# A change to a kernel

A Trainium2 kernel in raw Bass. Each change is traced through the code before it is run; then its result is given, and at the end why.

## The inputs

From the reference program:

~~~python
kernel_name = 'mk_gnn_preln_d1_gnn_r16_14283c'
_drawn_inputs = setup_inputs
def setup_inputs(seed: int=0):
    np.random.seed(seed)
    _w = jnp.asarray
    def _rec_inputs():
        import jax
        import jax.numpy as jnp
        _gk = jax.random.key(seed)
        x = -0.000202 + 1 * jax.random.normal(jax.random.fold_in(_gk, 1), (6250, 128), jnp.float32)
        src = jax.random.randint(jax.random.fold_in(_gk, 2), (200000,), 0, 6250, jnp.int32)
        dst = jnp.minimum((6250 * jax.random.uniform(jax.random.fold_in(_gk, 3), (200000,)) ** 2.0).astype(jnp.int32), 99999)
        _o = jnp.argsort(dst, stable=True)
        src = src[_o]
        dst = dst[_o]
        return (x, src, dst)
    x, src, dst = _rec_inputs()
    def _L0_gnn_setup():
        import jax, jax.numpy as jnp
        import numpy as np
        N = 3125
        E = 50000
        DIN = 128
        H = 256
        DOUT = 128
        NEG_SLOPE = 0.01
        def _lin(key, din, dout):
            return jax.random.normal(key, (din, dout), jnp.float32) * (1.0 / np.sqrt(din))
        def _sage_conv(x, src, dst, Wl, bl, Wr):
            agg = jax.ops.segment_max(x[src], dst, num_segments=x.shape[0])
            agg = jnp.where(jnp.isfinite(agg), agg, 0.0)
            return agg @ Wl + bl + x @ Wr
        key = jax.random.key(seed)
        ks = jax.random.split(key, 10)
        return {'x': jax.random.normal(ks[0], (N, DIN), jnp.float32), 'edge_index': jax.random.randint(ks[1], (2, E), 0, N, dtype=jnp.int64), 'Wl1': _lin(ks[2], DIN, H), 'bl1': jnp.zeros((H,), jnp.float32), 'Wr1': _lin(ks[3], DIN, H), 'Wl2': _lin(ks[4], H, H), 'bl2': jnp.zeros((H,), jnp.float32), 'Wr2': _lin(ks[5], H, H), 'Wl3': _lin(ks[6], H, DOUT), 'bl3': jnp.zeros((DOUT,), jnp.float32), 'Wr3': _lin(ks[7], H, DOUT)}
    _L0_gnn_all = _L0_gnn_setup()
    _L0_gnn_in = {k: v for k, v in _L0_gnn_all.items() if k in ('Wl1', 'bl1', 'Wr1', 'Wl2', 'bl2', 'Wr2', 'Wl3', 'bl3', 'Wr3')}
    del _L0_gnn_all
    return {'x': x, 'src': src, 'dst': dst, 'L0_gnn_Wl1': _L0_gnn_in['Wl1'], 'L0_gnn_bl1': _L0_gnn_in['bl1'], 'L0_gnn_Wr1': _L0_gnn_in['Wr1'], 'L0_gnn_Wl2': _L0_gnn_in['Wl2'], 'L0_gnn_bl2': _L0_gnn_in['bl2'], 'L0_gnn_Wr2': _L0_gnn_in['Wr2'], 'L0_gnn_Wl3': _L0_gnn_in['Wl3'], 'L0_gnn_bl3': _L0_gnn_in['bl3'], 'L0_gnn_Wr3': _L0_gnn_in['Wr3']}
def setup_inputs(seed=0):
    import zlib
    import numpy as np
    out = dict(_drawn_inputs(seed))
    spreads = {'L0_gnn_bl1': (0.0, 0.27), 'L0_gnn_bl2': (0.0, 0.1), 'L0_gnn_bl3': (0.0, 0.285)}
    factors = {}
    for name, (base, spread) in spreads.items():
        noise = np.random.default_rng([zlib.crc32(name.encode()), seed]).standard_normal(out[name].shape)
        drawn = base * np.exp(spread * noise) if base else spread * noise
        out[name] = jnp.asarray(drawn.astype(out[name].dtype))
    for name, factor in factors.items():
        out[name] = (out[name] * factor).astype(out[name].dtype)
    return out
~~~

## The kernel

This version passes the check below. Parts that the changes do not touch are left out, as marked.

~~~python
from contextlib import ExitStack
import concourse.bass as bass
from concourse import mybir
ALU = mybir.AluOpType
ACT = mybir.ActivationFunctionType
AXIS = mybir.AxisListType
F32 = mybir.dt.float32
BF16 = mybir.dt.bfloat16
I32 = mybir.dt.int32
U32 = mybir.dt.uint32
P = 128
BLOCKS = 7
BLOCK_COLS = 8
RING_COLS = BLOCKS * BLOCK_COLS
CHAINS = 4
RUNS = CHAINS * P
BANK = 512
GROUPS = RING_COLS // CHAINS
BLOCK_GROUPS = BLOCK_COLS // CHAINS
TURNS = 2 * GROUPS + 1
STORES = 5
CHUNKS = (6, 11, 12, 12, 8)
ACT_TILES = (4, 8, 9, 8, 4)
POOL_TILES = (2, 3, 3, 4)
VARS_AFTER = (4, 8, 6, 3)
RECIPROCAL_AFTER = 4
DMA = 16
LOWEST = -3.4028234663852886e38
TOP_EXPONENT = 0x7F000000
SLOPE = 0.01
EPS = 1e-5
NO_NODE = 1 << 20
TILE_MASK = 0x7FFFFF80
def gnn_program(nc, x, src, dst, weights, out, nodes):
    NODES, F_IN = x.shape
    RUN = src.shape[1]
    edge_dst = dst[1:1 + src.shape[0] * RUN].rearrange("(r j) -> r j", j=RUN)
    dst_seen = bass.AP(dst.tensor, 0, [[RUN, P], [P * RUN, CHAINS], [1, RUN + 2]])
    COLS = CHAINS * RUN
    TILES = NODES // P
    STEPS = -(-COLS // RING_COLS)
    LAST = COLS - (STEPS - 1) * RING_COLS
    HEAD_STEPS = len(CHUNKS)
    FROM = [sum(CHUNKS[:s]) for s in range(HEAD_STEPS + 1)]
    PAIRS = TILES // 2
    END_TILES = -(-nodes // P)
    PAIR_TILES = [min(2, END_TILES - 2 * q) for q in range(PAIRS)]
# ... lines 48 to 52 left out
    F_MAX = max(max(s) for s in shapes)
    KC_MAX = F_MAX // P
    LATE_BLOCK = BLOCKS - 2
    LATE = LAST - LATE_BLOCK * BLOCK_COLS
    EARLY = COLS - LATE
    EARLY_GROUPS, LATE_GROUPS = EARLY // CHAINS, LATE // CHAINS
    NO_EDGES, EARLY_ROWS = 0, 1
    LATE_ROWS = EARLY_ROWS + P * EARLY
    PATCHED = LATE_ROWS + P * LATE
    LOG_ROWS = PATCHED + RUNS
    SIGNED = STEPS * BLOCKS + 1
    assert TILES % 2 == 0 and PAIRS % STORES == 0 and (BLOCKS - 1) * BLOCK_COLS < LAST
    assert LAST % CHAINS == 0 and KC_MAX * RUNS <= 2 * BANK and CHAINS * F_MAX <= 2 * BANK
    def width(b, last):
        return max(0, min(BLOCK_COLS, LAST - b * BLOCK_COLS)) if last else BLOCK_COLS
    def used_blocks(last):
        return [b for b in range(BLOCKS) if width(b, last)]
    OPENING = [CHAINS if b == LATE_BLOCK else width(b, True) for b in range(BLOCKS)]
    LANDED = [DMA * ((STEPS - 1) * BLOCK_COLS + OPENING[b]) for b in range(BLOCKS)]
    STORES_OF = [width(b, False) // CHAINS for b in range(BLOCKS)]
    LOGGED = [DMA * ((STEPS - 1) * STORES_OF[b] + width(b, True) // CHAINS) for b in range(BLOCKS)]
    tables = [nc.dram_tensor(f"features_{l}", (END_TILES * P, s[0]), F32).ap()
              for l, s in enumerate(shapes)]
    widths = sorted({s[0] for s in shapes})
    logs = {w: nc.dram_tensor(f"running_max_log_{w}", (LOG_ROWS, w), F32).ap() for w in widths}
    with ExitStack() as ctx:
        def sb(name, shape, dt=F32):
            return ctx.enter_context(nc.sbuf_tensor(name, shape, dt))
        def ps(name, shape, dt=F32):
            return ctx.enter_context(nc.psum_tensor(name, shape, dt))
        def sem(name):
            return ctx.enter_context(nc.semaphore(name))
# ... lines 85 to 102 left out
        PICK = CHAINS * 2 * P
# ... lines 104 to 119 left out
        part = sb("part", [P, 2])
        ident = sb("ident", [P, P])
        ones = sb("ones", [P, P])
        highest_fall = sb("highest_fall", [P, 1])
# ... lines 124 to 150 left out
        signs = [sb(f"signs{k}", [P, RUN], BF16) for k in range(2)]
        zeros = sb("zeros", [P, 2 * F_MAX])
        empty_row = sb("empty_row", [1, F_MAX])
        own_edges = sb("own_edges", [P, TILES])
# ... lines 155 to 166 left out
        banks = ps("banks", [P, 8, BANK])
        turn_ps = [banks[:, 0, :], banks[:, 6, :], banks[:, 7, :]]
        mm_ps = [banks[:, 1, :], banks[:, 2, :], banks[:, 3, :]]
        sum_ps = banks[:, 3:5, :].rearrange("p b f -> p (b f)")
        restart_ps = banks[:, 5, 0:RING_COLS]
# ... lines 172 to 178 left out
        dst_loaded, src_loaded, weights_loaded = sem("dst_loaded"), sem("src_loaded"), sem("weights_loaded")
# ... lines 180 to 200 left out
        in_turned, in_copied, own_mm, own_done = (
            sem("in_turned"), sem("in_copied"), sem("own_mm"), sem("own_done"))
# ... lines 203 to 212 left out
        BINS = NODES + 1
        SLOTS = BINS + P
        next_row = nc.dram_tensor("sort_next_row", (SLOTS, 1), F32).ap()
        sorted_src = nc.dram_tensor("sorted_src", (P * COLS, 1), I32).ap()
        sorted_dst = nc.dram_tensor("sorted_dst", (P * COLS, 1), I32).ap()
# ... lines 218 to 232 left out
        LAYERS = len(shapes)
        LOADS = 6
        CONSTS = 16 + 2 * CHAINS
        PREP = 21 + 2 * CHAINS
        ENDS = 12
        KEPT = 1 + LATE_GROUPS
        N_WEIGHTS = 3 * LAYERS * DMA
        CHUNKS_TO = [sum(k for k, _ in shapes[:l]) // P for l in range(LAYERS + 1)]
        PER_OUT = PAIRS // STORES * DMA
        FIRSTS = (STEPS - 1) * BLOCKS + sum(width(b, True) > CHAINS for b in range(BLOCKS))
        def log_block(l, step, b, at, columns):
            w = shapes[l][0]
            if isinstance(step, int) and step == STEPS - 1 and b >= LATE_BLOCK:
                late = logs[w][LATE_ROWS:PATCHED, :].rearrange("(p c) f -> p (c f)", p=P)
                at += (b - LATE_BLOCK) * BLOCK_COLS
                return late[:, at * w:(at + columns) * w]
            early = logs[w][EARLY_ROWS:LATE_ROWS, :].rearrange("(p c) f -> p (c f)", p=P)
            return early[:, bass.ds((step * BLOCKS + b) * (BLOCK_COLS * w) + at * w, columns * w)]
        def run_neighbours(runs):
            own_runs = runs.rearrange("(h p) j -> p h j", p=P)
            pairs = [(prev_last[1:P, :], own_runs[0:P - 1, :, RUN - 1]),
                     (prev_last[0:1, 1:CHAINS], own_runs[P - 1:P, 0:CHAINS - 1, RUN - 1]),
                     (next_first[0:P - 1, :], own_runs[1:P, :, 0]),
                     (next_first[P - 1:P, 0:CHAINS - 1], own_runs[0:1, 1:CHAINS, 0])]
            return pairs
        block = ctx.enter_context(nc.Block())
        @block.gpsimd
        def _(pool):
# ... lines 261 to 300 left out
            with pool.If(pool.value_load(unsorted[0:1, 0:1], min_val=0, max_val=1 << 24)):
# ... lines 302 to 312 left out
                with pool.Fori(0, COLS) as g:
                    sort_group(g, True)
                pool.wait_ge(sort_put[1], DMA * COLS)
                pool.wait_ge(sort_put[2], DMA * COLS)
# ... lines 317 to 325 left out
            for l, (w, _n) in enumerate(shapes):
                def open_layer():
                    if l == 0:
                        pool.wait_ge(h0_stored, DMA * HEAD_STEPS)
                        pool.wait_ge(block_scanned, SIGNED * l + 1)
                    else:
                        for b in reversed(range(STORES)):
                            pool.wait_ge(h_stored[b], PER_OUT * l)
                        pool.wait_ge(block_scanned, SIGNED * l + 1)
                        pool.wait_ge(logged[0], LOGGED[0] * l)
                def gather(i, first, last):
                    for b in used_blocks(last):
# ... lines 338 to 344 left out
                        for u in range(width(b, last)):
# ... lines 346 to 350 left out
                            ).then_inc(late_landed if last and b == LATE_BLOCK and u >= CHAINS else landed[b], DMA)
                gather(0, True, False)
                with pool.Fori(1, STEPS - 1) as i:
                    gather(i, False, False)
                gather(STEPS - 1, False, True)
                pool.wait_ge(prep_done, PREP)
                pool.wait_ge(empty_stored, DMA * len(widths))
# ... lines 358 to 374 left out
        def _(dve):
# ... lines 376 to 382 left out
            dve.memset(empty_row[:, :], LOWEST).then_inc(const_done, 1)
            dve.memset(zeros[:, :], 0.0).then_inc(const_done, 1)
            dve.memset(node_bits[:, 0:1], P - 1).then_inc(const_done, 1)
            dve.memset(node_bits[:, 1:2], TILE_MASK).then_inc(const_done, 1)
# ... lines 387 to 389 left out
            dve.wait_ge(const_done, 10)
            dve.tensor_scalar(ident[:, :], lane[:, 0:P], part[:, 0:1], None, ALU.is_equal).then_inc(const_done, 1)
            dve.tensor_scalar(node[:, 0, :], lane[:, 0:TILES], float(P), part[:, 0:1],
                              ALU.mult, ALU.add).then_inc(const_done, 1)
# ... lines 394 to 402 left out
            def statistics(s):
                dve.wait_ge(x_loaded[s], DMA)
                if s:
                    dve.wait_ge(var_done, FROM[s])
                for k in range(CHUNKS[s]):
                    if s and k == RECIPROCAL_AFTER:
                        normalise(s - 1)
                    dve.bn_stats(stats[:, k, :], x_all[:, FROM[s] + k, :]).then_inc(stats_done, 1)
                dve.wait_ge(stats_done, FROM[s + 1])
                for k in range(CHUNKS[s]):
                    dve.bn_aggr(mean_var[:, FROM[s] + k, :], stats[:, k, :]).then_inc(var_done, 1)
            def normalise(s):
                t = slice(FROM[s], FROM[s + 1])
                dve.wait_ge(std_done, s + 1)
                dve.reciprocal(rstd[:, t], std[:, t]).then_inc(norm_ready, 1)
                dve.wait_ge(norm_ready, 2 * s + 1)
                dve.scalar_tensor_tensor(out=shift[:, t], in0=mean_var[:, t, 0], scalar=-1.0,
                                         in1=rstd[:, t], op0=ALU.mult, op1=ALU.mult).then_inc(norm_ready, 1)
# ... lines 421 to 436 left out
            def stage_first():
                dve.tensor_copy(stage[:, 0:BLOCKS - 1, :].rearrange("p b (j h) -> p (b j) h", h=CHAINS),
                                src_runs.rearrange("p (h j) -> p j h", h=CHAINS)[:, 0:(BLOCKS - 1) * BLOCK_GROUPS, :]
                                ).then_inc(first_staged, 1)
            dve.wait_ge(src_loaded, DMA)
            stage_first()
            def restarts():
                dve.tensor_scalar(restart_turns[:, :, 1:RUN], falls[:, :, 1:RUN], 0.0, LOWEST,
                                  ALU.not_equal, ALU.mult).then_inc(restarted, 1)
# ... lines 446 to 484 left out
            with dve.If(dve.value_load(unsorted[0:1, 0:1], min_val=0, max_val=1 << 24)):
# ... lines 486 to 497 left out
                with dve.Fori(0, COLS) as g:
                    sort_group(g, True)
                dve.wait_ge(sort_done, DMA * (3 + LOADS))
                dve.tensor_tensor(falls, dst_w[:, :, 0:RUN], dst_runs, ALU.subtract).then_inc(sort_bins, 1)
# ... lines 502 to 561 left out
            for h in range(CHAINS):
                dve.tensor_scalar(diag[:, h, :], ident[:, :], passes[:, h:h + 1], None,
                                  ALU.mult).then_inc(pass_diag, 1)
            dve.wait_ge(pass_spread, 1)
            dve.tensor_scalar(pass_row[:, :], carry_ps[:, 0:RUNS],
                              -LOWEST, LOWEST, ALU.mult, ALU.add).then_inc(pass_diag, 1)
            for l, (w, n) in enumerate(shapes):
                kc = w // P
                def group(g):
                    at = g % GROUPS * CHAINS * w
                    return ring[:, at:at + CHAINS * w]
                across = [P, CHAINS, 2 * P]
                def pick_slot(i):
                    return picks[:, bass.ds(i * PICK, PICK)].rearrange("p (h v) -> p h v", h=CHAINS)
                def pick_from(i):
                    dve.tensor_tensor(pick_slot(i), lane_ps.unsqueeze(1).to_broadcast(across),
                                      pick_bounds[:, 0, bass.ds(i * CHAINS, CHAINS)].unsqueeze(2).to_broadcast(across),
                                      ALU.is_ge).then_inc(pick_lower, 1)
                def pick_not_below(i):
                    dve.wait_ge(pick_ready, i + 1)
                    dve.tensor_tensor(not_below[:, :, :], lane_ps.unsqueeze(1).to_broadcast(across),
                                      pick_bounds[:, 1, bass.ds(i * CHAINS, CHAINS)].unsqueeze(2).to_broadcast(across),
                                      ALU.is_ge).then_inc(pick_upper, 1)
                def pick_below(i):
                    dve.wait_ge(pick_lower, i + 1)
                    dve.wait_ge(pick_upper, i + 1)
                    dve.tensor_tensor(pick_slot(i), pick_slot(i), not_below[:, :, :],
                                      ALU.subtract).then_inc(pick_ready, 1)
                def stage_block(i, b, ahead):
                    dve.tensor_copy(stage[:, b, :],
                                    src_t[:, bass.ds((i + ahead) * RING_COLS + b * BLOCK_COLS, BLOCK_COLS)]
                                    ).then_inc(block_scanned, 1)
                def keep_lead(g):
                    dve.wait_ge(lead_kept, KEPT * l + g + 1)
                    dve.copy_predicated(late_lead[:, 0:CHAINS * w].rearrange("p (h f) -> p h f", h=CHAINS),
                                        lead_goes_on[:, g, :].unsqueeze(2).to_broadcast([P, CHAINS, w]),
                                        group(LAST // CHAINS - LATE_GROUPS + g).rearrange("p (h f) -> p h f", h=CHAINS)
                                        ).then_inc(lead_kept, 1)
                def scan_step(i, last, picking):
                    groups = LAST // CHAINS if last else GROUPS
                    for g in range(groups):
                        b, k = divmod(g, BLOCK_GROUPS)
                        carried = TURNS if g == 0 else 0
                        dve.wait_ge(turn, carried + 2 * g)
                        dve.tensor_tensor(
                            sum_ps[:, 0:CHAINS * w].rearrange("p (h f) -> p h f", h=CHAINS),
                            group(g - 1).rearrange("p (h f) -> p h f", h=CHAINS),
                            restart_ps[:, g * CHAINS:(g + 1) * CHAINS].unsqueeze(2).to_broadcast([P, CHAINS, w]),
                            ALU.add).then_inc(turn, 1)
                        if k:
                            dve.sem_inc(group_scanned, 1)
                        if g == groups - 1:
                            dve.wait_ge(turn, 2 * g + 1)
                            nxt = 0 if last else (i + 1) * RING_COLS
                            dve.tensor_copy(restart_ps, restart_all[:, bass.ds(nxt, RING_COLS)]).then_inc(turn, 1)
                        if k == 0:
                            dve.wait_ge(turn, carried + 2 * g + 1)
                            if b == 0:
                                stage_block(i, BLOCKS - 1, 0)
                            elif last:
                                stage_block(0, b - 1, 0)
                            else:
                                stage_block(i, b - 1, 1)
                            if last and g == groups - 1:
                                keep_lead(1)
                            dve.wait_ge(landed[b], i * (DMA * BLOCK_COLS) + (LANDED[b] * l + DMA * OPENING[b] if last else
                                                                               LANDED[b] * l + DMA * BLOCK_COLS))
                        elif last and b == LATE_BLOCK:
                            dve.wait_ge(turn, carried + 2 * g + 1)
                            keep_lead(0)
                            dve.wait_ge(late_landed, DMA * CHAINS * (l + 1))
                        dve.wait_ge(turn, carried + 2 * g + 1)
                        dve.tensor_tensor(group(g), sum_ps[:, 0:CHAINS * w], group(g), ALU.max).then_inc(turn, 1)
                        if g == 0:
                            dve.sem_inc(turn, -TURNS)
                        if picking and k and b == 1:
                            pick_from(i)
                        elif picking and k and b == 2:
                            pick_not_below(i)
                        elif picking and k and b == 3:
                            pick_below(i)
                    if last:
                        dve.wait_ge(turn, 2 * groups + 1)
                        dve.sem_inc(turn, -(2 * groups + 1))
                        dve.sem_inc(block_scanned, 1)
                        keep_lead(LATE_GROUPS - 1)
                def end_rows():
                    dve.wait_ge(below_counted, TILES + 2)
                    dve.wait_ge(run_kept, TILES)
                    of_run, of_chain, first = run_id[:, :, 0], run_id[:, :, 1], run_id[:, :, 2]
                    dve.tensor_tensor(own_edges[:, :], upto[:, :], below[:, :], ALU.subtract).then_inc(ends_step, 1)
                    dve.scalar_tensor_tensor(out=in_run[:, :], in0=of_run, scalar=float(EARLY), in1=of_chain,
                                             op0=ALU.mult, op1=ALU.add).then_inc(ends_step, 1)
                    dve.scalar_tensor_tensor(out=in_patch[:, :], in0=of_run, scalar=float(CHAINS), in1=of_chain,
                                             op0=ALU.mult, op1=ALU.add).then_inc(ends_step, 1)
                    dve.tensor_tensor(leads_run[:, :], first, node[:, 0, :], ALU.is_equal).then_inc(ends_step, 1)
                    dve.tensor_scalar(late_shift[:, :], of_run, float(LATE - EARLY), float((P - 1) * EARLY),
                                      ALU.mult, ALU.add).then_inc(ends_step, 1)
                    dve.wait_ge(ends_step, 5)
                    dve.scalar_tensor_tensor(out=in_run[:, :], in0=upto[:, :], scalar=CHAINS / 2, in1=in_run[:, :],
                                             op0=ALU.mult, op1=ALU.add).then_inc(ends_step, 1)
                    dve.scalar_tensor_tensor(out=late_shift[:, :], in0=upto[:, :],
                                             scalar=2.0 * (EARLY_GROUPS + 1) - RUN - 0.5, in1=late_shift[:, :],
                                             op0=ALU.is_ge, op1=ALU.mult).then_inc(ends_step, 1)
                    dve.wait_ge(ends_step, 7)
                    dve.scalar_tensor_tensor(out=in_run[:, :], in0=in_run[:, :],
                                             scalar=float(COLS // 2 - CHAINS + EARLY_ROWS), in1=late_shift[:, :],
                                             op0=ALU.add, op1=ALU.add).then_inc(ends_step, 1)
                    dve.wait_ge(ends_step, 8)
                    dve.scalar_tensor_tensor(out=in_patch[:, :], in0=in_patch[:, :], scalar=float(PATCHED),
                                             in1=in_run[:, :], op0=ALU.add, op1=ALU.subtract).then_inc(ends_step, 1)
                    dve.wait_ge(ends_step, 9)
                    dve.tensor_tensor(in_patch[:, :], in_patch[:, :], leads_run[:, :], ALU.mult).then_inc(ends_step, 1)
                    dve.wait_ge(ends_step, 10)
                    dve.tensor_tensor(in_run[:, :], in_run[:, :], in_patch[:, :], ALU.add).then_inc(ends_step, 1)
                    dve.wait_ge(ends_step, 11)
                    dve.scalar_tensor_tensor(out=end_row[:, 0:TILES], in0=own_edges[:, :], scalar=0.0,
                                             in1=in_run[:, :], op0=ALU.is_gt, op1=ALU.mult).then_inc(ends_step, 1)
                dve.wait_ge(const_done, CONSTS)
                if l == 0:
                    dve.sem_inc(pick_ready, 1)
                    dve.wait_ge(restart_staged, 1)
                    dve.wait_ge(h0_stored, DMA * HEAD_STEPS)
                dve.memset(group(GROUPS - 1), 0.0).then_inc(turn, TURNS)
                if l == 0:
                    with dve.Fori(0, PAIRS) as i:
                        scan_step(i, False, True)
                    with dve.Fori(PAIRS, STEPS - 1) as i:
                        scan_step(i, False, False)
                    end_rows()
                else:
                    with dve.Fori(0, STEPS - 1) as i:
                        scan_step(i, False, False)
                dve.memset(late_lead[:, :], LOWEST).then_inc(lead_kept, 1)
                scan_step(STEPS - 1, True, False)
                dve.wait_ge(pass_diag, CHAINS + 1)
                for c in range(kc):
                    dve.wait_ge(carry_turned, CHUNKS_TO[l] + c + 1)
                    dve.tensor_tensor_scan(carry_scan[:, c, 1:RUNS + 1], pass_row[:, :],
                                           carry_ps[:, c * RUNS:(c + 1) * RUNS], 0.0,
                                           ALU.add, ALU.max).then_inc(carried_on, 1)
                dve.wait_ge(patch_landed, DMA * CHAINS * (l + 1))
                dve.wait_ge(lead_kept, KEPT * (l + 1))
                dve.tensor_tensor(patch[:, 0:CHAINS * w], patch[:, 0:CHAINS * w], late_lead[:, 0:CHAINS * w],
                                  ALU.max).then_inc(lead_joined, 1)
                dve.wait_ge(lead_joined, l + 1)
                patch_rows = patch[:, 0:CHAINS * w].rearrange("p (h f) -> p h f", h=CHAINS)
                for c in range(kc):
                    dve.wait_ge(incoming_turned, CHUNKS_TO[l] + c + 1)
                    dve.tensor_tensor(patch_rows[:, :, c * P:(c + 1) * P], patch_rows[:, :, c * P:(c + 1) * P],
                                      back_ps[:, c * RUNS:(c + 1) * RUNS].rearrange("p (h f) -> p h f", h=CHAINS),
                                      ALU.max).then_inc(patched, 1)
                def mask(q):
                    b = q % 3
                    dve.wait_ge(agg_turned, PAIRS * l + q + 1)
                    wide = PAIR_TILES[q] * w
                    dve.tensor_scalar(finite[b][:, 0:wide], turn_ps[b][:, 0:wide].bitcast(I32),
                                      TOP_EXPONENT, TOP_EXPONENT, ALU.bitwise_and, ALU.bitwise_xor
                                      ).then_inc(mask_done, 1)
                def guard(q):
                    b = q % 3
                    dve.wait_ge(mask_done, PAIRS * l + q + 1)
                    dve.wait_ge(agg_zeroed, PAIRS * l + 3 + max(0, q - 2))
                    dve.sem_inc(guard_open, 1)
                    wide = PAIR_TILES[q] * w
                    dve.copy_predicated(agg[b][:, 0:wide], finite[b][:, 0:wide], turn_ps[b][:, 0:wide]
                                        ).then_inc(agg_done, 1)
                def add_own(q):
                    b = q % 3
                    dve.wait_ge(z_ready, PAIRS * l + q + 1)
                    wide = PAIR_TILES[q] * n
                    dve.tensor_tensor(z_sum[b][:, 0:wide], mm_ps[b][:, 0:wide],
                                      own[:, q * 2 * n:q * 2 * n + wide], ALU.add).then_inc(sum_done, 1)
                def leaky(q):
                    b = q % 3
                    kept = PER_OUT * l + DMA * (q // STORES)
                    wide = PAIR_TILES[q] * n
                    dve.wait_ge(sum_done, PAIRS * l + q + 1)
                    if l < LAYERS - 1:
                        if kept:
                            dve.wait_ge(h_stored[q % STORES], kept)
                        dve.scalar_tensor_tensor(out=h_out[q % STORES][:, 0:wide], in0=z_sum[b][:, 0:wide],
                                                 scalar=SLOPE, in1=z_sum[b][:, 0:wide],
                                                 op0=ALU.mult, op1=ALU.max).then_inc(h_done, 1)
                    else:
                        dve.scalar_tensor_tensor(out=mm_ps[b][:, 0:wide], in0=z_sum[b][:, 0:wide],
                                                 scalar=SLOPE, in1=z_sum[b][:, 0:wide],
                                                 op0=ALU.mult, op1=ALU.max).then_inc(leaked, 1)
                def residual(q):
                    b = q % 3
                    wide = PAIR_TILES[q] * n
                    dve.wait_ge(leaked, q + 1)
                    dve.wait_ge(h_stored[q % STORES], PER_OUT * l + DMA * (q // STORES))
                    dve.tensor_tensor(h_out[q % STORES][:, 0:wide], mm_ps[b][:, 0:wide],
                                      own[:, TILES * n + q * 2 * n:TILES * n + q * 2 * n + wide],
                                      ALU.add).then_inc(h_done, 1)
                dve.wait_ge(own_done, END_TILES * (l + 1))
                if l == LAYERS - 1:
                    dve.wait_ge(residual_loaded, DMA)
                for q in range(PAIRS + 2):
                    if q < PAIRS:
                        mask(q)
                    if q >= 2:
                        leaky(q - 2)
                    if q < PAIRS:
                        guard(q)
                    if 1 <= q <= PAIRS:
                        add_own(q - 1)
                    if q >= 2 and l == LAYERS - 1:
                        residual(q - 2)
        @block.tensor
        def _(pe):
            pe.sem_inc(below_counted, 2)
            pe.wait_ge(order_checked, 2)
            pe.matmul(back_ps[:, 0:1], ones[:, :], disorder[:, :], start=True, stop=True).then_inc(order_summed, 1)
            pe.wait_ge(pass_diag, CHAINS)
            for h in range(CHAINS):
                mm = pe.matmul(carry_ps[:, h * P:(h + 1) * P], ones[:, :], diag[:, h, :], start=True, stop=True)
            mm.then_inc(pass_spread, 1)
            pe.wait_ge(weights_loaded, N_WEIGHTS)
            pe.wait_ge(pass_diag, CHAINS + 1)
            for l, (w, n) in enumerate(shapes):
                kc = w // P
                def own_turn(j, p):
                    pe.wait_ge(in_loaded[p], j * DMA + DMA * ((PAIRS - p) * l + 1))
                    for c in range(kc):
                        turn = pe.transpose(turn_ps[0][:, c * P:(c + 1) * P],
                                            h_in[p][:, c * P:(c + 1) * P], ident[:, :])
                    turn.then_inc(in_turned, 1)
                def own_project(j, p):
                    pe.wait_ge(in_copied, j * 2 + (END_TILES * l + p + 1))
                    for c in range(kc):
                        pe.matmul(mm_ps[p][:, 0:n], h_turned[p][:, c, :], wr_sb[l][:, c, :],
                                  start=(c == 0), stop=False)
                    pe.matmul(mm_ps[p][:, 0:n], ones[0:1, :], b_sb[l][:, :],
                              start=False, stop=True).then_inc(own_mm, 1)
                def own_pair(j):
                    for p in range(2):
                        own_turn(j, p)
                        own_project(j, p)
                def select_run(i, p):
                    pe.wait_ge(below_counted, i * 2 + (p + 1))
                    for h in range(CHAINS):
                        chosen = picks[:, bass.ds(i * PICK + (h * 2 + p) * P, P)]
                        pe.matmul(sel_ps[p][:, 0:RUN + 3], chosen, dst_low[:, h, :], start=(h == 0), stop=False)
                        mm = pe.matmul(sel_ps[p][:, 0:RUN + 3], chosen, dst_high[:, h, :],
                                       start=False, stop=(h == CHAINS - 1))
                    mm.then_inc(selected, 1)
                def select_pair(i):
                    pe.wait_ge(pick_ready, i + 2)
                    for p in range(2):
                        select_run(i, p)
                with pe.Fori(0, PAIRS - 1) as i:
                    if l == 0:
                        select_pair(i)
                    own_pair(i)
                if l == 0:
                    select_pair(PAIRS - 1)
                own_turn(PAIRS - 1, 0)
                own_project(PAIRS - 1, 0)
                if l == 0:
                    pe.wait_ge(below_counted, TILES + 2)
                pe.wait_ge(block_scanned, SIGNED * (l + 1) + BLOCKS - 1)
                for c in range(kc):
                    for h in range(CHAINS):
                        f = (LAST - CHAINS + h) * w + c * P
                        turn = pe.transpose(carry_ps[:, (c * CHAINS + h) * P:(c * CHAINS + h + 1) * P],
                                            ring[:, f:f + P], ident[:, :])
                    turn.then_inc(carry_turned, 1)
                for c in range(kc):
                    pe.wait_ge(carried_on, CHUNKS_TO[l] + c + 1)
                    for h in range(CHAINS):
                        turn = pe.transpose(back_ps[:, c * RUNS + h * P:c * RUNS + (h + 1) * P],
                                            carry_scan[:, c, h * P:(h + 1) * P], ident[:, :])
                    turn.then_inc(incoming_turned, 1)
                def turn_pair(q):
                    b = q % 3
                    if q >= 3:
                        pe.wait_ge(agg_done, PAIRS * l + q - 2)
                    for t in range(PAIR_TILES[q]):
                        k = 2 * q + t
                        pe.wait_ge(end_landed[k], DMA * (l + 1))
                        for c in range(kc):
                            turn = pe.transpose(turn_ps[b][:, t * w + c * P:t * w + (c + 1) * P],
                                                ring[:, k * w + c * P:k * w + (c + 1) * P], ident[:, :])
                    turn.then_inc(agg_turned, 1)
                def project_pair(q):
                    b = q % 3
                    pe.wait_ge(agg_done, PAIRS * l + q + 1)
                    if q >= 3:
                        pe.wait_ge(h_done, PAIRS * l + q - 2)
                    for t in range(PAIR_TILES[q]):
                        for c in range(kc):
                            mm = pe.matmul(mm_ps[b][:, t * n:(t + 1) * n],
                                           agg[b][:, t * w + c * P:t * w + (c + 1) * P],
                                           wl_sb[l][:, c, :], start=(c == 0), stop=(c == kc - 1))
                    mm.then_inc(z_ready, 1)
                pe.wait_ge(own_done, END_TILES * (l + 1))
                if l == 0:
                    pe.wait_ge(ends_step, ENDS)
                turn_pair(0)
                for q in range(1, PAIRS):
                    turn_pair(q)
                    project_pair(q - 1)
                project_pair(PAIRS - 1)
        @block.scalar
        def _(act):
            def deviation(s):
                t = slice(FROM[s], FROM[s + 1])
                act.wait_ge(var_done, FROM[s + 1])
                nc.scalar.activation(std[:, t], mean_var[:, t, 1], ACT.Sqrt, bias=eps[:, 0:1]).then_inc(std_done, 1)
            act.wait_ge(const_done, 1)
            nc.scalar.activation(warm[:, :], eps[:, :], ACT.Sqrt).then_inc(act_ready, 1)
            act.wait_ge(act_ready, 1)
            deviation(0)
            for s in range(HEAD_STEPS):
                act.wait_ge(norm_ready, 2 * (s + 1))
                for k in range(ACT_TILES[s]):
                    if s < HEAD_STEPS - 1 and k == VARS_AFTER[s]:
                        deviation(s + 1)
                    t = FROM[s] + k
                    nc.scalar.activation(h0_all[:, t, :], x_all[:, t, :], ACT.Relu, bias=shift[:, t:t + 1],
                                         scale=rstd[:, t:t + 1]).then_inc(h0_done, 1)
                if s < HEAD_STEPS - 1 and VARS_AFTER[s] == ACT_TILES[s]:
                    deviation(s + 1)
            act.wait_ge(const_done, CONSTS)
            act.sem_inc(upto_counted, 1)
            act.wait_ge(pass_diag, CHAINS + 1)
            for b in range(3):
                nc.scalar.activation(agg[b][:, :], zeros[:, :], ACT.Copy).then_inc(agg_zeroed, 1)
            for l, (w, n) in enumerate(shapes):
                if l == 0:
                    act.wait_ge(h0_stored, DMA * HEAD_STEPS)
                else:
                    for b in range(STORES):
                        act.wait_ge(h_stored[b], PER_OUT * l)
                if l == LAYERS - 1:
                    act.dma_start(own[:, TILES * n:TILES * (n + F_IN)].rearrange("p (t f) -> p t f", f=F_IN),
                                  x.rearrange("(t p) f -> p t f", p=P)).then_inc(residual_loaded, DMA)
                def load(tile, p):
                    act.dma_start(h_in[p][:, 0:w], tables[l][bass.ds(tile * P, P), :]).then_inc(in_loaded[p], DMA)
                def keep_turned(j, p, more):
                    act.wait_ge(in_turned, j * 2 + (END_TILES * l + p + 1))
                    nc.scalar.activation(h_turned[p][:, :, :].rearrange("p c m -> p (c m)")[:, 0:w],
                                         turn_ps[0][:, 0:w], ACT.Copy).then_inc(in_copied, 1)
                    if more:
                        load(j * 2 + (p + 2), p)
                def keep_own(j, p):
                    act.wait_ge(own_mm, j * 2 + (END_TILES * l + p + 1))
                    act.wait_ge(weights_loaded, N_WEIGHTS)
                    nc.scalar.activation(own[:, bass.ds(j * (2 * n) + p * n, n)], mm_ps[p][:, 0:n],
                                         ACT.Copy).then_inc(own_done, 1)
                def count_run(j, p):
                    act.wait_ge(selected, j * 2 + (p + 1))
                    act.wait_ge(upto_counted, j * 2 + (p + 1))
                    nc.scalar.activation(signs[0][:, :], sel_ps[p][:, 0:RUN], ACT.Sign,
                                         bias=node[:, 1, bass.ds(j * 2 + p, 1)], scale=-1.0,
                                         accum_out=upto[:, bass.ds(j * 2 + p, 1)]).then_inc(upto_counted, 1)
                    nc.scalar.activation(run_id[:, bass.ds(j * 2 + p, 1), :].rearrange("p a b -> p (a b)"),
                                         sel_ps[p][:, RUN:RUN + 3], ACT.Copy).then_inc(run_kept, 1)
                    act.wait_ge(below_counted, j * 2 + (p + 2))
                    nc.scalar.activation(signs[1][:, :], sel_ps[p][:, 0:RUN], ACT.Sign,
                                         bias=node[:, 2, bass.ds(j * 2 + p, 1)], scale=-1.0,
                                         accum_out=below[:, bass.ds(j * 2 + p, 1)]).then_inc(below_counted, 1)
                def keep_pair(j, loads):
                    if l == 0:
                        for p in range(2):
                            count_run(j, p)
                    for p in range(PAIR_TILES[j] if isinstance(j, int) else 2):
                        keep_turned(j, p, p < loads)
                        keep_own(j, p)
                load(0, 0)
                load(1, 1)
                with act.Fori(0, PAIRS - 2) as j:
                    keep_pair(j, 2)
                keep_pair(PAIRS - 2, PAIR_TILES[-1])
                keep_pair(PAIRS - 1, 0)
                for q in range(PAIRS):
                    b = q % 3
                    act.wait_ge(z_ready, PAIRS * l + q + 1)
                    nc.scalar.activation(agg[b][:, :], zeros[:, :], ACT.Copy).then_inc(agg_zeroed, 1)
        @block.sync
        def _(sp):
            x_rows = x.rearrange("(t p) f -> p t f", p=P)
            h0_rows = tables[0].rearrange("(t p) f -> p t f", p=P)
            def load_x(s):
                t = slice(FROM[s], FROM[s + 1])
                sp.dma_start(x_all[:, t, :], x_rows[:, t, :]).then_inc(x_loaded[s], DMA)
            for s in range(3):
                load_x(s)
            sp.dma_start(dst_w, dst_seen).then_inc(dst_loaded, DMA)
            for s in range(3, HEAD_STEPS):
                load_x(s)
            sp.dma_start(src_runs.rearrange("p (h j) -> p h j", h=CHAINS),
                         src.rearrange("(h p) j -> p h j", p=P)).then_inc(src_loaded, DMA)
            for s in range(HEAD_STEPS):
                t = slice(FROM[s], FROM[s + 1])
                sp.wait_ge(h0_done, sum(ACT_TILES[:s + 1]))
                if s == HEAD_STEPS - 1:
                    sp.wait_ge(h0_last_done, 1)
                else:
                    sp.wait_ge(h0_rest_done, s + 1)
                sp.dma_start(h0_rows[:, t, :], h0_all[:, t, :]).then_inc(h0_stored, DMA)
            for l, (wl, bl, wr) in enumerate(weights):
                sp.dma_start(wr_sb[l][:, :, :], wr.rearrange("(c p) n -> p c n", p=P)).then_inc(weights_loaded, DMA)
                sp.dma_start(wl_sb[l][:, :, :], wl.rearrange("(c p) n -> p c n", p=P)).then_inc(weights_loaded, DMA)
                sp.dma_start(b_sb[l][:, :], bl.rearrange("(a n) -> a n", a=1)).then_inc(weights_loaded, DMA)
            sp.wait_ge(const_done, CONSTS)
            for w in widths:
                sp.dma_start(logs[w][NO_EDGES:EARLY_ROWS, :], empty_row[:, 0:w]).then_inc(empty_stored, DMA)
            for l, (w, n) in enumerate(shapes):
                def log_step(i, last):
                    for b in used_blocks(last):
                        c, columns = b * BLOCK_COLS, width(b, last)
                        if columns > CHAINS:
                            sp.wait_ge(group_scanned, i * BLOCKS + (FIRSTS * l + b + 1))
                            sp.dma_start(log_block(l, i, b, 0, CHAINS), ring[:, c * w:(c + CHAINS) * w]
                                         ).then_inc(logged[b], DMA)
                        sp.wait_ge(block_scanned, i * BLOCKS + (SIGNED * l + BLOCKS + b + 1))
                        at = columns - CHAINS
                        sp.dma_start(log_block(l, i, b, at, CHAINS), ring[:, (c + at) * w:(c + columns) * w]
                                     ).then_inc(logged[b], DMA)
                with sp.Fori(0, STEPS - 1) as i:
                    log_step(i, False)
                log_step(STEPS - 1, True)
                sp.wait_ge(patched, CHUNKS_TO[l + 1])
                sp.dma_start(logs[w][PATCHED:LOG_ROWS, :].rearrange("(p h) f -> p (h f)", p=P),
                             patch[:, 0:CHAINS * w]).then_inc(patch_stored, DMA)
                made = tables[l + 1] if l < LAYERS - 1 else out
                for q in range(PAIRS):
                    sp.wait_ge(h_done, PAIRS * l + q + 1)
                    tiles = PAIR_TILES[q]
                    rows = made[q * 2 * P:(q * 2 + tiles) * P, :]
                    sp.dma_start(rows.rearrange("(t p) f -> p t f", p=P),
                                 h_out[q % STORES][:, 0:tiles * n].rearrange("p (t f) -> p t f", f=n)
                                 ).then_inc(h_stored[q % STORES], DMA)
            for b in range(STORES):
                sp.wait_ge(h_stored[b], PER_OUT * LAYERS)
def kernel(**inputs):
    import numpy as np
    import concourse.bacc as bacc
    from concourse.bass_utils import run_bass_kernel_spmd
    x = np.ascontiguousarray(inputs["x"])
    nodes, features = x.shape
    edges = inputs["src"].shape[0]
    rows = -(-nodes // (2 * P)) * 2 * P
    runs = CHAINS * P
    run = -(-edges // (4 * P)) * 4 // CHAINS
    def filled(a, size, fill):
        whole = np.full(size, fill, a.dtype)
        whole[:a.shape[0]] = a
        return whole.reshape(runs, -1)
    x_rows = np.zeros((rows, features), x.dtype)
    x_rows[:nodes] = x
    arrays = {
        "x": x_rows,
        "src": filled(np.asarray(inputs["src"]), runs * run, 0),
        "dst": np.concatenate([[-1], filled(np.asarray(inputs["dst"]), runs * run, NO_NODE).ravel(), [1 << 24]]
                              ).astype(np.int32),
    }
    layers = [f"L0_gnn_{part}{l}" for l in (1, 2, 3) for part in ("Wl", "bl", "Wr")]
    for name in layers:
        arrays[name] = np.ascontiguousarray(inputs[name])
    nc = bacc.Bacc("TRN2", target_bir_lowering=False, num_devices=1)
    given = {
        name: nc.dram_tensor(name, a.shape, mybir.dt.from_np(a.dtype), kind="ExternalInput").ap()
        for name, a in arrays.items()
    }
    out = nc.dram_tensor("out", (-(-nodes // P) * P, arrays["L0_gnn_Wl3"].shape[1]), F32, kind="ExternalOutput").ap()
    weights = [tuple(given[name] for name in layers[3 * l:3 * l + 3]) for l in range(3)]
    gnn_program(nc, given["x"], given["src"], given["dst"], weights, out, nodes)
    r = run_bass_kernel_spmd(nc, [arrays], core_ids=[0])
    return r.results[0]["out"][:nodes]
~~~

## The check

Each version is built for the chip and then run in the instruction-level simulator with its race detector on. The run must end, and the outputs must be finite and agree with the reference within bounds. A version can fail by a data race, a semaphore race, a deadlock, NaN or inf, wrong values, a read of memory that it has not written, or a refusal by the build. The simulator fills memory that was never written with NaN and refuses most reads of bytes that still belong to an earlier tile. The race detector takes semaphore waits and drains, with what follows from them, as order. Queue order serves between TensorE's matmuls and transposes, except in the row-tile case below; on another engine it does not order a compute instruction's write after an earlier compute instruction's read, whatever the distance. It also counts as data races, when nothing orders them, two engines on one PSUM bank and 32-partition quadrant, reads included; two matmuls from different row tiles of one tiling mode into one bank and quadrant; and two Pool instructions in which different Q7 cores both read or both write the same 16 partitions, the cores being counted from each operand's start partition. A wait on an engine's compute instruction covers its earlier compute instructions. Most reads of SBUF or PSUM bytes last written under another tensor's name are refused, padding included.

## Change 1, to the kernel above

~~~diff
--- before.py
+++ after.py
@@ -771,6 +771,9 @@
                         residual(q - 2)
         @block.tensor
         def _(pe):
+            def keep_busy(times):
+                for _ in range(times):
+                    pe.matmul(mm_ps[0][:, :], ident[:, :], zeros[:, :], start=True, stop=True)
             pe.sem_inc(below_counted, 2)
             pe.wait_ge(order_checked, 2)
             pe.matmul(back_ps[:, 0:1], ones[:, :], disorder[:, :], start=True, stop=True).then_inc(order_summed, 1)
@@ -857,6 +860,7 @@
                                            wl_sb[l][:, c, :], start=(c == 0), stop=(c == kc - 1))
                     mm.then_inc(z_ready, 1)
                 pe.wait_ge(own_done, END_TILES * (l + 1))
+                keep_busy(12)
                 if l == 0:
                     pe.wait_ge(ends_step, ENDS)
                 turn_pair(0)
~~~

### Trace

1. Hunk one defines `keep_busy(times)` in the tensor block: each trip issues `pe.matmul(mm_ps[0][:, :], ident[:, :], zeros[:, :], start=True, stop=True)`. It writes PSUM bank 1 and reads SBUF `ident` and `zeros`, with no semaphore. Hunk two calls `keep_busy(12)` once per layer, after `pe.wait_ge(own_done, END_TILES * (l + 1))` and before the `ends_step` wait and `turn_pair(0)`.

2. Sizes. 6250 nodes pad to 6400, so TILES = 50, PAIRS = 25, END_TILES = 49, and the last PAIR_TILES entry is 1. Layer widths are (128,256), (256,256), (256,128), so F_MAX = 256. `zeros` is [128, 512] and `ident` [128, 128], both F32. The output is 128 x 512 fp32, or 2 KiB, exactly one bank. The Trainium skill on the TensorEngine allows a moving operand of 128x512 for every dtype. Both operands are in SBUF and start at partition 0, so the instruction is legal.

3. Are `zeros` and `ident` written before PE reads them? `dve.memset(zeros[:, :], 0.0)` and the `ident` tensor_scalar run early on DVE. PE passed `pe.wait_ge(pass_diag, CHAINS + 1)`, met by later DVE compute instructions, and a wait on a compute instruction covers its engine's earlier compute instructions. `diag` itself is computed from `ident`. No printed line writes either buffer again; ACT only reads `zeros` into `agg`. The operands are ready.

4. Does ACT still read bank 1 when the twelve matmuls start? `keep_own` reads `mm_ps[p]` and increments `own_done` once per tile. The layer's reads number 24 pairs x 2 + 1 = 49. PE waits for 49, 98 and 147 at l = 0, 1, 2, just before the call. The last reader, tile 48 with p = 0, uses `mm_ps[0]` and is included.

5. Does DVE still read bank 1 from the layer before? The last pair there is q = 24, b = 0, so `add_own(24)` reads `mm_ps[0]`. It leads to `sum_done`, `leaky(24)`, `h_done`, SP's store, `h_stored`, ACT's `wait_ge(h_stored[b], PER_OUT * l)`, `load`, `in_loaded` and then PE's `own_turn`. All of that precedes this layer's own projections, and so the new call.

6. The more serious question is aliasing. Lines 172 to 178, which place `sel_ps`, `lane_ps`, `carry_ps` and `back_ps`, are left out. Before the new call PE transposes into `back_ps`, and DVE then reads it for `patched`. The earlier code reached `project_pair(0)` only after `end_landed`, which plausibly follows the patch, while the new call waits only on `own_done`. Should `back_ps` include bank 1, DVE's read would race.

7. The printed lines answer it. PE writes `carry_ps` and `back_ps` after `block_scanned` and `carried_on`, before any wait on the layer's final `own_done`. ACT's `keep_own` of tile 48 may then still be reading `mm_ps[0]`. Neither DVE's scan nor `carried_on` waits for that read; at l = 0 the `below_counted` wait covers only `count_run`, which precedes `keep_own` on ACT. Were either buffer in bank 1, the version before the change would have a bank conflict between PE and ACT, yet it passes. Hence neither is there.

8. `sel_ps` in bank 1? `select_run(i+1, 0)` waits on `below_counted` from `count_run(i, 1)`, which precedes `keep_own(i, 0)`'s read of bank 1, so sharing would conflict in the passing kernel. `lane_ps` is read by DVE through the picks while `own_project` repeatedly overwrites bank 1, so it cannot sit there either. `restart_ps` is bank 5 and `sum_ps` banks 3 and 4, as printed.

9. Later users. `project_pair(0)` writes `mm_ps[0]` on PE with `start=(c == 0)`; the skill's PSUM rules have matmuls complete in order and `first_mm` overwrite, so stale zeros cannot add in. The own accumulation group ended with `stop=True` and was evacuated, so clearing the bits of bank 1 loses nothing. DVE's next read, `add_own(0)`, waits for `z_ready`. Its `mask` reads banks 0, 6 and 7.

10. Semaphores and progress. The twelve matmuls neither wait nor increment, and each earlier count is unchanged. They only delay PE, and no other engine needs the order altered. All full-array matmuls use one tile, so no row-tile conflict arises.

11. Weighing: no fault is found. The riskiest access is the write to bank 1 while DVE may still be patching from `back_ps`; the missing placement is fixed by step 7, and `pe.wait_ge(own_done, END_TILES * (l + 1))` closes the only live reader of that bank. The forecast is that it passes.

Verdict before the run: it passes the check (chance of passing: 94 in 100).

### Result

The version passed the check. It also gave the right result on a Trainium2 chip.

## Why change 1 passed

A near version failed with a data race:

~~~text
PsumBankConflict: PSUM bank conflict (core 0): PE WRITE(banks) and the earlier Activation READ(banks) both use PSUM bank 1, partitions 0-31, and nothing orders them: the earlier instruction is Activation instruction #339 and engine PE is only synchronized with Activation instructions through #338.
Prior Instruction I-6059 : ACT Activation wait:S[weights_loaded]>=144 out=[dt.float32@own_set+12288:[[12800, 128], [1, 256]]] in=[dt.float32@banks_set+512:[[4096, 128], [1, 256]], 0, 1, 0] func=ActivationFunctionType.Copy  update:S[own_done]++1
[cut]
~~~

From that version to this one:

~~~diff
--- before.py
+++ after.py
@@ -838,5 +838,4 @@
                                             carry_scan[:, c, h * P:(h + 1) * P], ident[:, :])
                     turn.then_inc(incoming_turned, 1)
-                keep_busy(12)
                 def turn_pair(q):
                     b = q % 3
@@ -862,4 +861,5 @@
                     mm.then_inc(z_ready, 1)
                 pe.wait_ge(own_done, END_TILES * (l + 1))
+                keep_busy(12)
                 if l == 0:
                     pe.wait_ge(ends_step, ENDS)
~~~

The riskiest access is the first `keep_busy` write to `mm_ps[0]`, PSUM bank 1. ACT's `keep_own` for tile 48 (p = 0) may still be reading that bank. `pe.wait_ge(own_done, END_TILES * (l + 1))` closes this: with 49 `keep_own` copies per layer it demands 49, 98 and 147, and tile 48's copy is the last of each layer.

The near version issued `keep_busy(12)` before that wait. Its message names ACT's copy with `update:S[own_done]++1`, reading `banks_set+512` (bank 1) and writing `own_set+12288`, which is 48 x 256. The layer therefore has n = 256. PE was synchronized only through #338, one short of #339; #338 is likely the `keep_turned` copy that raises `in_copied`. Moving the call below the wait adds the missing order.

Each matmul fills exactly one bank, 512 fp32. The following `project_pair(0)` runs on PE too and opens with `start=(c == 0)`, so the zeros are overwritten. The deciding rule is in the check and in the Trainium skill on PSUM: two engines on one bank and quadrant, reads included, need an order. The chip run also gave the right result.

The trace in hindsight. The forecast was right. Step 4 decided it: tile 48's copy is the last bank 1 reader, and `own_done` at 49, 98, 147 covers it.

Step 8 is false for `sel_ps`: "sharing would conflict in the passing kernel". `own_project(i, 1)` waits on `in_copied` from `keep_turned(i, 1)`, which ACT issues after `keep_own(i, 0)`, so that bank 1 read is ordered before `select_run(i+1, 0)`. The wait it cites is also misread: after `pe.sem_inc(below_counted, 2)`, `select_run(i+1, 0)` needs 2i + 3, which `count_run(i, 0)` already reaches, not `count_run(i, 1)`. Sharing would be harmless here anyway: `count_run`'s reads precede tile 48's copy on ACT, so `own_done` covers them.

Steps 6 to 8 inferred placements from left-out lines. The pass settles the doubt about `back_ps` for the checker, and the near message supports step 7: PE was indeed not ordered after tile 48's read.

To carry over. When filler matmuls are added into a live PSUM bank, find that bank's last reader on another engine and check that the wait covering it stands before the first added write.
